# A change to a kernel

A Trainium2 kernel in Tile. Each change is traced through the code before it is run; then its result is given, and at the end why.

## The inputs

From the reference program:

~~~python
kernel_name = 'mk_decoder_postln_d1_seqx_r4_3c0ffb'
~~~

The reference program's inputs, by name, type and shape:

~~~text
x: float32 [16, 512, 256]
ctx_512: float32 [16, 64, 128]
L0_attn_pre_norm_w: float32 [256]
L0_attn_in_proj_w: float32 [768, 256]
L0_attn_short_w: float32 [768, 1, 3]
L0_attn_short_b: float32 [768]
L0_attn_log_poles: float32 [256, 16, 1]
L0_attn_residues: float32 [256, 16]
L0_attn_D_skip: float32 [256]
L0_attn_out_proj_w: float32 [256, 256]
L0_attn_post_norm_w: float32 [256]
L0_attn_l1_w: float32 [672, 256]
L0_attn_l2_w: float32 [672, 256]
L0_attn_l3_w: float32 [256, 672]
L0_xattn_Wk: float32 [256, 256]
L0_xattn_bk: float32 [256]
L0_xattn_Wq: float32 [256, 256]
L0_xattn_bq: float32 [256]
L0_xattn_Wv: float32 [256, 256]
L0_xattn_bv: float32 [256]
L0_xattn_Wck: float32 [128, 256]
L0_xattn_bck: float32 [256]
L0_xattn_Wcq: float32 [256, 256]
L0_xattn_bcq: float32 [256]
L0_xattn_Wcv: float32 [128, 256]
L0_xattn_bcv: float32 [256]
L0_xattn_Wp: float32 [256, 256]
L0_xattn_bp: float32 [256]
L0_ffn_U1: float32 [256, 64]
L0_ffn_V1: float32 [64, 1024]
L0_ffn_b1: float32 [1024]
L0_ffn_U2: float32 [1024, 64]
L0_ffn_V2: float32 [64, 256]
L0_ffn_b2: float32 [256]
~~~

## The kernel

This version passes the check below. Parts that the changes do not touch are left out, as marked.

~~~python
from contextlib import ExitStack
import concourse.bass as bass
import concourse.tile as tile
from concourse import mybir
from concourse._compat import with_exitstack
from concourse.masks import make_identity
F32 = mybir.dt.float32
I32 = mybir.dt.int32
AF = mybir.ActivationFunctionType
ALU = mybir.AluOpType
AX = mybir.AxisListType
PSUM = bass.MemoryType.PSUM
DRAM = bass.MemoryType.DRAM
P = 128
NEG = -1.0e30
HEADS = 16
HD = 16
SLOT = 32
VS = 17
VA = HEADS * VS + SLOT - VS + 1
HOLD = 1
FULL = (P, P)
SLOT_OF = (1, 0, 2, 3)
class Buf:
    def __init__(self, cls):
        self.cls, self.seen, self.left, self.slot, self.t = cls, [], 0, None, None
class View(Buf):
    def __init__(self, cls, shape):
        self.shape, self.tile_ = shape, None
        super().__init__(cls)
    @property
    def t(self):
        return self.shape(self.tile_)
    @t.setter
    def t(self, tile_):
        self.tile_ = tile_
class Op:
    def __init__(self, n, engines, cost, lat, prio, fn):
        self.n, self.engines, self.cost, self.lat, self.prio, self.fn = n, engines, cost, lat, prio, fn
        self.deps, self.users, self.bufs = set(), [], []
        self.ready, self.start, self.end, self.engine = 0.0, None, None, None
        self.tiling, self.urgent = FULL, False
# ... lines 43 to 50 stand in the diff
        o.tiling, o.urgent = tiling, urgent
        self.ops.append(o)
        o.deps.update(after)
        o.bufs.extend(holds)
        for items, writes in ((r, False), (w, True)):
            for item in items:
                b, part = item if isinstance(item, tuple) else (item, None)
                for p2, o2, w2 in b.seen:
                    if (writes or w2) and o2 is not o and (part is None or p2 is None or part == p2):
                        o.deps.add(o2)
                b.seen.append((part, o, writes))
# ... lines 62 to 68 stand in the diff
        if o.urgent or o.tiling == FULL:
            return 0
        return self.HOLD if tiling == FULL else -self.STAY / 2
    def schedule(self):
        import heapq
        for o in self.ops:
            for d in o.deps:
                d.users.append(o)
            for b in o.bufs:
                b.left += 1
        waits = {o: len(o.deps) for o in self.ops}
        free = {c: [(0.0, n) for n in range(len(ts))] for c, ts in self.tiles.items()}
        cand = {e: [] for e in self.ENGINES}
        until = dict.fromkeys(self.ENGINES, 0.0)
        events, left, done = [0.0], len(self.ops), []
        tiling = FULL
# ... lines 85 to 97 left out
        while left:
# ... lines 99 to 102 left out
            for e in self.ENGINES:
# ... lines 104 to 106 left out
                while cand[e]:
# ... lines 108 to 112 left out
                    if chosen is not None and o.prio - self.STAY >= rank:
                        break
                    if o.ready <= now and startable(o, now):
                        rank_ = o.prio + (self.change(o, tiling) if e == "PE" else 0)
                        if chosen is None or rank_ < rank:
                            chosen, rank = o, rank_
                        if e != "PE":
# ... lines 120 to 127 left out
                if e == "PE" and o.tiling != tiling:
                    o.empty = self.EMPTY[tiling[1]]
                    tiling = o.tiling
# ... lines 131 to 133 left out
                o.end = until[e] + o.lat
# ... lines 135 to 147 left out
                for u in o.users:
                    waits[u] -= 1
                    u.ready = max(u.ready, o.end if u.engines == [e] and not o.lat else o.end + self.CROSS)
# ... lines 151 to 153 left out
    def emit(self):
        for o in self.schedule():
            for b in o.bufs:
                b.t = self.tiles[b.cls][b.slot[1]]
            o.fn(o.engine)
@with_exitstack
def decoder_layer(
    ctx: ExitStack,
    tc: tile.TileContext,
    x: bass.AP,
    cross: bass.AP,
    pre_w: bass.AP,
    in_wT: bass.AP,
    conv_w: bass.AP,
    conv_b: bass.AP,
    poles: bass.AP,
    resid: bass.AP,
    skip: bass.AP,
    out_wT: bass.AP,
    post_w: bass.AP,
    l1T: bass.AP,
    l2T: bass.AP,
    l3T: bass.AP,
    wq: bass.AP,
    bq: bass.AP,
    wk: bass.AP,
    bk: bass.AP,
    wv: bass.AP,
    bv: bass.AP,
    wcq: bass.AP,
    bcq: bass.AP,
    wck: bass.AP,
    bck: bass.AP,
    wcv: bass.AP,
    bcv: bass.AP,
    wp: bass.AP,
    bp: bass.AP,
    u1: bass.AP,
    v1: bass.AP,
    b1: bass.AP,
    u2: bass.AP,
    v2: bass.AP,
    b2: bass.AP,
    out: bass.AP,
):
    nc = tc.nc
    B, T, D = x.shape
    TC, CC = cross.shape[1:]
    KD = D // P
    NT = T // P
    NZ = 3 * KD
    NS = poles.shape[2]
# ... lines 206 to 208 left out
    RANK, DFF = v1.shape
    NH = DFF // P
    G = HEADS * SLOT // P
    HPG = HEADS // G
    assert T == 512 and D == 256 and TC == 64 and CC == P and B <= 32 and FE == P // NT
    const = ctx.enter_context(tc.tile_pool(name="const", bufs=1))
    dram = ctx.enter_context(tc.tile_pool(name="dram", bufs=1, space=DRAM))
    ident = const.tile([P, P], F32, name="ident")
    make_identity(nc, ident)
    mask_qk = const.tile([P, P], F32, name="mask_qk")
    nc.gpsimd.memset(mask_qk, 0.0)
    nc.gpsimd.affine_select(
        out=mask_qk, in_=mask_qk, compare_op=ALU.is_ge, fill=NEG, base=0,
        pattern=[[-1, P]], channel_multiplier=1,
# ... lines 223 to 230 stand in the diff
        return [home.tile(shape, F32, name=f"{name}{k}") for k in range(n)]
    def pe(n):
        return 0.005 + 0.00167 * n
    def tiled(n):
        return 0.005 + 0.00167 * n
    def dve(n):
        return 0.16 + n / 960.0
    def act(n, bias=False):
        return 0.18 + n / 1200.0 + (0.12 if bias else 0.0)
    def pool_(n):
        return 0.2 + n / 470.0
    TR = 0.44
    ROWS4, ROWS2, COLS4, COLS2, BOTH = (SLOT, P), (P // 2, P), (P, SLOT), (P, P // 2), (P // 2, SLOT)
    def copy(e, dst, src):
        if e == "DVE":
            nc.vector.tensor_copy(dst, src)
        else:
            nc.scalar.copy(dst, src)
    def rsqrt_op(small, col, scl, eps, prio, cs=slice(0, NT)):
        def fn(e):
            st = small.t[:, cs, :]
            nc.gpsimd.tensor_scalar(st[:, :, 8:9], st[:, :, col : col + 1], scl, eps, ALU.mult, ALU.add)
            nc.gpsimd.tensor_tensor(st[:, :, 8:9], st[:, :, 8:9], mhalf[:, cs].unsqueeze(2), ALU.pow)
        plan.op("POOL", 1.4, fn, prio, r=[small], w=[(small, "r")])
    def rms_ops(x, prio):
        sq, junk = Buf("small"), Buf("junk")
        for c in range(NT):
            plan.op(
                "ACT", act(D) + 0.2,
                lambda e, c=c: nc.scalar.activation(
                    junk.t, x.t[:, c, :], AF.Square, accum_out=sq.t[:, c, 0:1]
                ),
                prio, r=[(x, c)], w=[(sq, c), junk],
# ... lines 264 to 277 stand in the diff
            ps = Buf("mm")
            def tr(e, k=k, ps=ps):
                for c in range(NT):
                    nc.tensor.transpose(ps.t[:, bass.ts(c, P)], view(src.t)[:, c, bass.ts(k, P)], ident)
            plan.op("PE", TR, tr, prio, r=[src], w=[ps])
            plan.op(
                "ACT DVE", (act(T), dve(T)), lambda e, k=k, ps=ps: copy(e, dst.t[:, k, :], ps.t), prio,
                r=[ps], w=[(dst, k)],
            )
        return dst
    R8 = 8
    NR = D // HPG
    with ExitStack() as front:
        fp_ = front.enter_context(tc.tile_pool(name="front", bufs=1))
# ... lines 292 to 304 stand in the diff
        inw = fp_.tile([P, KD, 3 * D], F32, name="inw")
        prew = fp_.tile([P, KD], F32, name="prew")
        cw = fp_.tile([P, NZ, 3], F32, name="cw")
        cb = fp_.tile([P, NZ], F32, name="cb")
        xv = fp_.tile([P, D, NT * B], F32, name="xv")
        lprow = dram.tile([D, NS], F32, name="lprow")
        near = fp_.tile([P, (D + 1) * NS], F32, name="near")
        nc.gpsimd.memset(near[:, D * NS :], 0.0)
# ... lines 313 to 334 stand in the diff
        XV, HPAD, NEAR, INW, CW, LP, W = (Buf("none") for _ in range(7))
        pool["none"] = [None] * 7
        marks = []
        def at_seq(b):
            return marks[b : b + 1] if b >= 0 else ()
        def load_in(dst, src, prio, w, after=()):
            plan.op("SP", 0.4, lambda e: nc.sync.dma_start(out=dst, in_=src), prio, w=w, lat=4.0, after=after)
        def project(b):
            pr = b * 100
            x_ = View("x", lambda t: t.rearrange("p (c d) -> p c d", c=NT))
            plan.op(
                "SP", 0.4,
                lambda e: nc.sync.dma_start(out=x_.t, in_=x[b].rearrange("(c p) d -> p c d", p=P)), pr - 1000,
                w=[x_], lat=4.0, after=at_seq(b - 3),
            )
            if b == 0:
                load_in(prew, pre_w, -900, [(INW, "p")])
                for k in range(KD):
                    load_in(inw[:, k, :], in_wT[bass.ts(k, P), :], -900, [(INW, k)])
                load_in(cw, conv_w, -890, [(CW, 0)])
                load_in(cb, conv_b, -890, [(CW, 1)])
                for k in range(KD):
                    plan.op(
                        "DVE", 0.9,
                        lambda e, k=k: nc.vector.tensor_scalar(
                            inw[:, k, :], inw[:, k, :], prew[:, k : k + 1], None, ALU.mult
                        ),
# ... lines 362 to 368 stand in the diff
            for m in (2, 4, 3, 5, 0, 1):
                ps, t = Buf("mm"), Buf("row")
                def mm(e, m=m, ps=ps):
                    for k in range(KD):
# ... lines 373 to 379 stand in the diff
                        t.t, ps.t, AF.Identity, bias=cb[:, m : m + 1], scale=cw[:, m, 2:3]
                    ),
                    pr + 10, r=[ps, CW], w=[t],
                )
                for lag in (1, 2):
                    plan.op(
                        "DVE", dve(T) + 0.05,
                        lambda e, m=m, lag=lag, ps=ps, t=t: nc.vector.scalar_tensor_tensor(
                            t.t[:, lag:], ps.t[:, 0 : T - lag], cw[:, m, 2 - lag : 3 - lag], t.t[:, lag:],
                            ALU.mult, ALU.add,
                        ),
                        pr + 10, r=[ps], w=[t],
                    )
                zs[m] = t
                if m < KD:
                    plan.op(
                        "SP", 0.4,
                        lambda e, m=m, t=t: nc.sync.dma_start(out=gates[b][:, bass.ts(m, T)], in_=t.t), pr,
                        r=[t], lat=3.0,
                    )
            for k in range(KD):
                plan.op(
                    "POOL", 1.3,
                    lambda e, a=zs[KD + k], c=zs[2 * KD + k]: nc.gpsimd.tensor_tensor(a.t, a.t, c.t, ALU.mult),
                    pr, r=[zs[2 * KD + k]], w=[zs[KD + k]],
                )
            for k in range(KD):
# ... lines 407 to 410 left out
                plan.op("PE", TR, tr, pr, r=[zs[KD + k]], w=[ps])
                plan.op(
                    "ACT DVE", (1.04, 1.04),
                    lambda e, k=k, ps=ps: copy(
                        e, xv[:, bass.ts(k, P), b :: B].rearrange("p d j -> p j d"),
                        ps.t.rearrange("p (j d) -> p j d", j=NT),
                    ),
                    pr, r=[ps], w=[(XV, (b, k))],
                )
        for b in range(B):
            project(b)
        for k, (dst, src) in enumerate(((lp, poles), (rs, resid))):
            load_in(dst[:, :, 0:NS], src, 100 + k, [(LP, k)], at_seq(0))
        load_in(sk, skip, 102, [(LP, 2)], at_seq(0))
        load_in(lprow.rearrange("(k p) n -> p k n", p=P), poles, 110, [(NEAR, "row")], at_seq(1))
        plan.op(
            "SP", 0.4,
            lambda e: nc.sync.dma_start(
                out=near[:, 0 : D * NS],
                in_=lprow.rearrange("d n -> (d n)").unsqueeze(0).to_broadcast([P, D * NS]),
            ),
            110, r=[(NEAR, "row")], w=[(NEAR, n) for n in range(8)], lat=9.0,
        )
        ps = Buf("mm")
        def turn_poles(e, ps=ps):
            for n, src in enumerate((lp, rs)):
                for c in range(HPG):
                    cols = ident.rearrange("p (q c r) -> p q c r", c=HPG, r=R8)[:, :, c, :]
                    for k in range(KD):
                        nc.tensor.matmul(
                            ps.t[bass.ts(c, SLOT), bass.ts(n * KD + k, NR // KD)], src[:, k, :], cols,
                            start=True, stop=True,
                        )
        plan.op("PE", 1.5, turn_poles, 170, r=[LP], w=[ps])
        for n, t in enumerate((lpT, rsT)):
            plan.op(
                "DVE", 0.25, lambda e, n=n, t=t, ps=ps: nc.vector.tensor_copy(t, ps.t[:, bass.ts(n, NR)]), 170,
                r=[ps], w=[(LP, f"T{n}")],
            )
        for k in range(KD):
            h = Buf("h")
            for n in range(NS):
                ee = Buf("e")
                plan.op(
                    "ACT", 0.36,
                    lambda e, k=k, n=n, ee=ee: nc.scalar.activation(
                        ee.t, steps, AF.Exp, scale=lp[:, k, n : n + 1]
                    ),
                    160, r=[(LP, 0)], w=[ee],
# ... lines 460 to 472 stand in the diff
                r=[h], w=[(HPAD, k)], lat=3.0,
            )
        plan.op(
            "SP", 0.4, lambda e: nc.sync.dma_start(out=hpad[D : D + 1, :], in_=zero_row), 160, w=[(HPAD, KD)],
            lat=3.0,
        )
        for n in range(8):
            plan.op(
                "ACT", 0.75,
                lambda e, n=n: nc.scalar.activation(
                    near[:, bass.ts(n, T)], near[:, bass.ts(n, T)], AF.Exp, scale=back
# ... lines 484 to 554 stand in the diff
                    pc, r=[(LP, "T0")], w=[(far, r)],
# ... lines 556 to 587 stand in the diff
                for par in range(2):
# ... lines 589 to 598 stand in the diff
        parts_ = [0]
        def fetch(dst, src):
            parts_[0] += 1
            n = parts_[0]
            load_in(dst, src, 450, [(W, n)], at_seq(min(2 + n // 4, B - 2)))
        def load(src, shape, name):
            t = weights.tile(shape, F32, name=name)
            fetch(t, src)
            return t
        def rows(src, name):
            return load(src.rearrange("(k p) f -> p k f", p=P), [P, src.shape[0] // P, src.shape[1]], name)
        def heads_in(src, kk, dst):
            flat = Buf("row")
            parts_[0] += 1
            n = parts_[0]
            plan.op(
                "SP", 0.4, lambda e: nc.sync.dma_start(out=flat.t, in_=src[bass.ts(kk, P), :]), 450, w=[flat],
                lat=4.0, after=at_seq(2 + n // 4),
            )
            plan.op(
                "POOL", 0.8,
                lambda e: nc.gpsimd.tensor_copy(
                    dst, flat.t.rearrange("p (h s) -> p h s", s=SLOT)[:, :, 1 : 1 + HD]
# ... lines 622 to 624 left out
        def slotted(parts, k, name):
            t = weights.tile([P, k, HEADS, SLOT], F32, name=name)
            if len(parts) == 1:
                nc.gpsimd.memset(t, 0.0)
            for src, at in parts:
                for kk in range(k):
                    heads_in(src, kk, t[:, kk, :, at : at + HD])
            return t.rearrange("p k h s -> p k (h s)")
        def slotted_bias(parts, name):
            t = weights.tile([P, G], F32, name=name)
            nc.gpsimd.memset(t, 0.0)
            for src, at in parts:
                for r in range(HPG):
                    rows_at = r * SLOT + at
                    fetch(t[rows_at : rows_at + HD, :], src[r * SLOT + 1 : r * SLOT + 1 + HD, :])
# ... lines 640 to 648 left out
        for n in range(2):
            for r in range(HPG):
                at = n * HPG * HD + r * HD
                fetch(bk_s[at : at + HD, :], bk[r * SLOT + 1 : r * SLOT + 1 + HD, n::2])
# ... lines 653 to 660 left out
        for k in range(KD):
            for wt in (w_l1, w_l2):
                plan.op(
                    "POOL", 2.0,
                    lambda e, k=k, wt=wt: nc.gpsimd.tensor_scalar(
                        wt[:, k, :], wt[:, k, :], postw[:, k : k + 1], None, ALU.mult
# ... lines 667 to 673 left out
        for n in range(2):
            half = bass.ts(n, RANK)
# ... lines 676 to 683 left out
        for par in range(2):
# ... lines 685 to 694 left out
        for n, src in enumerate((bv, bcv)):
# ... lines 696 to 702 left out
        bvb, ps = Buf("row"), Buf("mm")
        plan.op(
            "DVE", 0.4,
            lambda e: nc.vector.tensor_copy(
                bvb.t[:, 0 : KD * P].rearrange("p (k n) -> p k n", k=KD),
                bvt[:, 0, :].unsqueeze(2).to_broadcast([P, KD, P]),
# ... lines 709 to 716 left out
        plan.op("PE", 0.9, bias_mm, 900, r=[W, bvb], w=[ps])
        plan.op(
            "DVE", 0.4, lambda e: nc.vector.tensor_tensor(bias_p, ps.t[:, 0:D], bias_p, ALU.add), 900, r=[ps, W]
        )
        ctxT = weights.tile([CC, B * TC], F32, name="ctxT")
        cflat = cross.rearrange("b k c -> (b k) c")
        for n in range(B * TC // P):
            ct, ps_ = Buf("row"), Buf("mm")
            plan.op(
                "SP", 0.4, lambda e, n=n, ct=ct: nc.sync.dma_start(out=ct.t[:, 0:CC], in_=cflat[bass.ts(n, P), :]),
                900, w=[ct], lat=3.0, after=at_seq(4 + n),
            )
            plan.op(
                "PE", 0.15, lambda e, ct=ct, ps_=ps_: nc.tensor.transpose(ps_.t[:, 0:CC], ct.t[:, 0:CC], ident),
                900, r=[ct], w=[ps_],
            )
            plan.op(
                "ACT DVE", (0.3, 0.3), lambda e, n=n, ps_=ps_: copy(e, ctxT[:, bass.ts(n, P)], ps_.t[:, 0:CC]), 900,
# ... lines 735 to 739 left out
    psum = ctx.enter_context(tc.tile_pool(name="ps", bufs=1, space=PSUM, reuse_waits="tile"))
    scale = 1.0 / float(HD) ** 0.5
    pool = {
        "scores": tiles(psum, "scores", 1, [P, HPG, T]),
        "av": tiles(psum, "av", 1, [P, T]),
        "mm": tiles(psum, "mm", 3, [P, T]),
        "xt": tiles(kept, "xt", 5, [P, NT, D]),
        "yt": tiles(kept, "yt", 1, [P, KD, T]),
        "gate": tiles(kept, "gate", 1, [P, KD * T]),
        "y1": tiles(kept, "y1", 1, [P, NT, D]),
        "xT": tiles(kept, "xT", 3, [P, KD, T]),
        "gT": tiles(kept, "gT", 1, [P, NF, T]),
        "gE": tiles(kept, "gE", 1, [P, P]),
        "row": tiles(kept, "row", 6, [P, T]),
        "q": tiles(kept, "q", 11, [P, T]),
        "keys": tiles(kept, "keys", 5, [P, TC + T]),
        "kcs": tiles(kept, "kcs", 2, [P, 2, G, TC]),
        "ctx2": tiles(kept, "ctx2", 2, [CC, 2, TC]),
        "va": tiles(kept, "va", 2, [P, NT, VA]),
        "vc": tiles(kept, "vc", 2, [P, HEADS // 2, SLOT]),
        "maxes": tiles(kept, "maxes", 2, [P, NT, HPG, SLOT]),
        "ex": tiles(kept, "ex", 3, [P, HPG * T]),
        "nd": tiles(kept, "nd", 3, [P, 2, T]),
        "sums": tiles(kept, "sums", 2, [P // 2, P]),
        "dn": tiles(dram, "dn", 2, [2 * HPG, SLOT, 2, T]),
        "di": tiles(dram, "di", 2, [2 * HPG, 2, T]),
        "dk": tiles(dram, "dk", 2, [2 * HPG, SLOT, T]),
        "junk": tiles(kept, "junk", 1, [P, D]),
        "small": tiles(kept, "small", 8, [P, NT, 10]),
    }
    for t in pool["va"]:
        nc.gpsimd.memset(t, 0.0)
        nc.gpsimd.memset(t[:, :, 0 : HEADS * VS : VS], 1.0)
    for t in pool["vc"]:
        nc.gpsimd.memset(t, 0.0)
        nc.gpsimd.memset(t[:, :, 0:1], 1.0)
    for par in range(2):
        fixed = pool["row"][par]
        nc.gpsimd.memset(fixed, 0.0)
        nc.vector.tensor_scalar(fixed, fixed, first_rows[par], None, ALU.add)
        for t in pool["dk"]:
# ... lines 781 to 787 stand in the diff
    gelus_pe = [[] for _ in range(B + 3)]
    exps_pe = [[] for _ in range(B + 3)]
    def layernorm_ops(x, prio, at_once=NT):
        for c0 in range(0, NT, at_once):
            small, cs = Buf("small"), slice(c0, c0 + at_once)
            for c in range(c0, c0 + at_once):
                def stats(e, c=c, small=small):
                    nc.vector.bn_stats(small.t[:, c, 0:6], x.t[:, c, :])
                    nc.vector.bn_aggr(small.t[:, c, 6:8], small.t[:, c, 0:6])
                plan.op("DVE", 0.6, stats, prio, r=[(x, c)], w=[(small, c)])
            rsqrt_op(small, 7, 1.0, 1e-5, prio, cs)
            def shift(e, small=small, cs=cs):
                st = small.t[:, cs, :]
                nc.gpsimd.tensor_scalar(st[:, :, 9:10], st[:, :, 6:7], -1.0, None, ALU.mult)
                nc.gpsimd.tensor_tensor(st[:, :, 9:10], st[:, :, 9:10], st[:, :, 8:9], ALU.mult)
            plan.op("POOL", 0.5, shift, prio, w=[small])
            for c in range(c0, c0 + at_once):
                def norm(e, c=c, small=small):
                    st = small.t
                    nc.scalar.activation(
                        x.t[:, c, :], x.t[:, c, :], AF.Identity, bias=st[:, c, 9:10], scale=st[:, c, 8:9]
                    )
                plan.op("ACT", act(D, True) + 0.05, norm, prio, r=[small], w=[(x, c)])
    def to_tokens(xT, w, res, prio):
        for cp in range(NT // 2):
            ps = Buf("mm")
            for cc in range(2):
                for k in range(KD):
                    def mm(e, cp=cp, cc=cc, k=k, ps=ps):
                        nc.tensor.matmul(
                            ps.t[:, bass.ts(cc, D)], xT.t[:, k, bass.ts(2 * cp + cc, P)], w[:, k, :],
                            start=(k == 0), stop=(k == KD - 1),
                        )
                    plan.op("PE", pe(D), mm, prio, r=[xT], w=[ps])
            add_op(ps, res, res, cp, prio)
    def add_op(ps, src, dst, cp, prio):
        def fn(e):
            sl = slice(2 * cp, 2 * cp + 2)
            nc.vector.tensor_tensor(
                dst.t[:, sl, :], ps.t.rearrange("p (c d) -> p c d", c=2), src.t[:, sl, :], ALU.add
            )
        w = [(dst, 2 * cp), (dst, 2 * cp + 1)]
        plan.op("DVE", dve(T), fn, prio, r=[ps] + ([] if src is dst else [src]), w=w)
    def add_row(x, row, prio):
        def fn(e):
            nc.gpsimd.tensor_tensor(x.t, x.t, row.unsqueeze(1).to_broadcast([P, NT, D]), ALU.add)
        plan.op("POOL", pool_(NT * D), fn, prio, w=[x])
    def first_block(b, after):
# ... lines 836 to 851 stand in the diff
            plan.op(
                "POOL", pool_(T),
                lambda e, k=k: nc.gpsimd.tensor_tensor(
                    yt.t[:, k, :], yt.t[:, k, :], gate.t[:, bass.ts(k, T)], ALU.mult
                ),
                p0 - 100, r=[gate], w=[(yt, k)],
            )
        y1 = Buf("y1")
        for cp in range(NT // 2):
            ps = Buf("mm")
            for cc in range(2):
                for k in range(KD):
                    def outp(e, cp=cp, cc=cc, k=k, ps=ps):
                        nc.tensor.matmul(
                            ps.t[:, bass.ts(cc, D)], yt.t[:, k, bass.ts(2 * cp + cc, P)], outw[:, k, :],
                            start=(k == 0), stop=(k == KD - 1),
                        )
                    plan.op("PE", pe(D), outp, p0, r=[(yt, k)], w=[ps], after=after)
            add_op(ps, x_, y1, cp, p0)
        sq = rms_ops(y1, p0)
        for cp in range(NT // 2):
            sl = slice(2 * cp, 2 * cp + 2)
            plan.op(
                "POOL", pool_(T),
                lambda e, sl=sl: nc.gpsimd.tensor_tensor(x_.t[:, sl, :], x_.t[:, sl, :], y1.t[:, sl, :], ALU.add),
                p0, r=[(y1, 2 * cp), (y1, 2 * cp + 1)], w=[(x_, 2 * cp), (x_, 2 * cp + 1)],
            )
        scale_ops(y1, sq, p0, "ACT")
        zT = transposed(y1, lambda t: t, p0)
        gT = Buf("gT")
        for f in range(NF):
            halves = []
            for w in (w_l1, w_l2):
                ps = Buf("mm")
                for k in range(KD):
# ... lines 887 to 890 left out
                    gelus_pe[b].append(plan.op("PE", pe(T), mm, p1 - k, r=[(zT, k)], w=[ps]))
                    if f == HOLD:
# ... lines 893 to 895 left out
            ge = Buf("row")
# ... lines 897 to 901 left out
            plan.op(
                "DVE", dve(T),
                lambda e, f=f, pb=pb, ge=ge: nc.vector.tensor_tensor(
                    gT.t[:, f, :], pb.t, ge.t, ALU.mult
# ... lines 906 to 908 left out
        ps, ge, gE = Buf("mm"), Buf("row"), Buf("gE")
        def mm_e(e, ps=ps):
# ... lines 911 to 917 left out
        gelus_pe[b].append(plan.op("PE", 0.88, mm_e, p1, r=[zT], w=[ps], tiling=COLS4))
# ... lines 919 to 923 left out
        plan.op(
            "DVE", dve(P),
            lambda e, ps=ps, ge=ge: nc.vector.tensor_tensor(gE.t, ps.t[:, P : 2 * P], ge.t[:, 0:P], ALU.mult), p1,
            r=[ps, ge], w=[gE],
        )
        for cp in range(NT // 2):
# ... lines 930 to 943 left out
    def attention(b, x_):
        p0, p1, p3 = (b - 1) * 1000 + 600, b * 1000, (b + 1) * 1000 + 250
        xT = transposed(x_, lambda t: t, p0)
# ... lines 947 to 970 left out
        if b % 2 == 0:
# ... lines 972 to 980 left out
            plan.op(
# ... lines 982 to 986 left out
                p0, r=[ps], w=[kcs_of[-1]],
            )
        kcs = kcs_of[-1]
        twice, ps = Buf("ctx2"), Buf("mm")
# ... lines 991 to 1004 left out
        for half in range(2):
            part = bass.ts(half, TC)
            plan.op(
                "ACT DVE", (act(P), dve(P)),
                lambda e, half=half, part=part, ps=ps: copy(
# ... lines 1010 to 1069 left out
        def maxima(g):
            if g % 2 == 0:
                mxs[g] = mxs[g + 1] = Buf("maxes")
            q, kk, mx, par = qs[g], keys[g], mxs[g], g % 2
            ps_ = p1+10*g-50
            for use in (((1, TC), (0, TC)), ((2, TC), (3, None)), ((3, 0),)):
# ... lines 1076 to 1083 left out
                def mm(e, use=use, sc=sc):
                    at = 0
# ... lines 1086 to 1095 left out
                def mx_op(e, use=use, sc=sc):
# ... lines 1097 to 1103 left out
                    else:
                        at = (TC if i == 2 else 0) + i * P
# ... lines 1106 to 1121 left out
        def shifted(g):
# ... lines 1123 to 1127 left out
            for gg in range(g, g + 2):
                q = qs[gg]
                qas[gg], cqas[gg] = Buf("q"), Buf("q")
                for row, dst in ((self_rows[gg % 2], qas[gg]), (cross_rows[gg % 2], cqas[gg])):
                    plan.op(
                        "DVE", dve(T) + 0.05,
                        lambda e, row=row, dst=dst, q=q: nc.vector.scalar_tensor_tensor(
# ... lines 1135 to 1138 left out
        def sums(g0):
# ... lines 1140 to 1147 left out
            for uses in fills:
                sc, ex = Buf("scores"), Buf("ex")
                kqs = {g: (keys[g], qas[g]) for g, _ in uses}
                def mm(e, uses=uses, sc=sc):
                    at = 0
# ... lines 1153 to 1161 left out
                    "PE", sum(tiled(T - j * P) for _, j in uses), mm, p1 + 13,
# ... lines 1163 to 1171 left out
                at = 0
                for g, j in uses:
                    n = T - j * P
                    plan.op(
                        "POOL", 0.65,
                        lambda e, ex=ex, at=at: nc.gpsimd.affine_select(
                            out=ex.t.rearrange("p (r n) -> p r n", r=HPG)[:, :, at : at + P],
                            in_=ex.t.rearrange("p (r n) -> p r n", r=HPG)[:, :, at : at + P],
                            compare_op=ALU.is_ge, fill=0.0, base=0,
                            pattern=[[0, HPG], [1, P]], channel_multiplier=-1,
# ... lines 1182 to 1213 left out
                "PE", tiled(T) + 0.05, cm, p1 + 13, r=[kcs, cqas[g], cqas[g + 1]], w=[sc], tiling=(SLOT, P // 2),
# ... lines 1215 to 1223 left out
        def cross_sums(g):
            ex, pb_ = exc[g], p1 + 10 * g + 30
            cavs = [Buf("mm"), Buf("mm")]
            def cwm(e):
                for r in range(HPG):
                    for half in range(2):
                        part = bass.ts(half, TC)
# ... lines 1231 to 1234 left out
            plan.op("PE", tiled(T) + 0.05, cwm, pb_ - 6, r=[vc, ex], w=cavs, tiling=BOTH)
# ... lines 1236 to 1326 left out
    def ffn(b, x_):
        last = b == B - 1
        window, before = B + 1 if last else min(b + 3, B), len(x_.seen)
# ... lines 1330 to 1334 left out
        ps, pT = Buf("mm"), Buf("row")
# ... lines 1336 to 1341 left out
        for fp in range(NH // 2):
            hp = [Buf("mm"), Buf("mm")]
            def hm(e, fp=fp, hp=hp):
                for s in range(2):
                    half = bass.ts(s, RANK)
                    nc.tensor.matmul(hp[s].t, v1_s[half, bass.ts(fp, P)], pT.t[half, :], start=True, stop=True)
            gelus_pe[window].append(plan.op("PE", tiled(T), hm, p3, r=[pT], w=hp, tiling=ROWS2))
# ... lines 1349 to 1364 left out
            plan.op("PE", tiled(T), qm, p3 - 1, r=hT, w=[acc], tiling=COLS2)
        qT = Buf("row")
        plan.op("ACT DVE", (act(T), dve(T)), lambda e: copy(e, qT.t, acc.t), p3, r=[acc], w=[qT])
        for cp in range(NT // 2):
# ... lines 1369 to 1388 left out
    for b in range(B):
        x_ = first_block(b, begun)
# ... lines 1391 to 1416 left out
def kernel(**inputs):
# ... lines 1418 to 1421 left out
    at = {k[len("L0_attn_"):]: v for k, v in a.items() if k.startswith("L0_attn_")}
# ... lines 1423 to 1476 left out
~~~

## The check

Each version is built for the chip and then run in the instruction-level simulator with its race detector on. The run must end, and the outputs must be finite and agree with the reference within bounds. A version can fail by a data race, a semaphore race, a deadlock, NaN or inf, wrong values, a read of memory that it has not written, or a refusal by the build. The simulator fills memory that was never written with NaN and refuses most reads of bytes that still belong to an earlier tile. Tile gives a tile its slot at its first write; tiles of one tag take their slots in the order in which the code first writes them, while other ready work may be reordered; a deadlock over slots is found when the kernel is built. The race detector takes semaphore waits and drains, with what follows from them, as order. Queue order serves between TensorE's matmuls and transposes, except in the row-tile case below; on another engine it does not order a compute instruction's write after an earlier compute instruction's read, whatever the distance. It also counts as data races, when nothing orders them, two engines on one PSUM bank and 32-partition quadrant, reads included; two matmuls from different row tiles of one tiling mode into one bank and quadrant; and two Pool instructions in which different Q7 cores both read or both write the same 16 partitions, the cores being counted from each operand's start partition. A wait on an engine's compute instruction covers its earlier compute instructions. Most reads of SBUF or PSUM bytes last written under another tensor's name are refused, padding included.

## Change 1, to the kernel above

~~~diff
--- before.py
+++ after.py
@@ -43,8 +43,9 @@
 class Plan:
     ENGINES = ("PE", "DVE", "ACT", "POOL", "SP")
     CROSS = 0.18
-    def __init__(self, tiles):
+    def __init__(self, tiles, hold=0, stay=0):
         self.tiles, self.ops = tiles, []
+        self.HOLD, self.STAY = hold, stay
     EMPTY = {P: 0.215, P // 2: 0.16, P // 4: 0.145}
     def op(self, engines, cost, fn, prio, r=(), w=(), lat=0.0, after=(), tiling=FULL, urgent=False, holds=()):
         o = Op(len(self.ops), engines.split(), cost, lat, prio, fn)
@@ -62,7 +63,6 @@
                 if b not in o.bufs:
                     o.bufs.append(b)
         return o
-    HOLD, STAY = 1000, 1000
     def change(self, o, tiling):
         if o.tiling == tiling:
             return -self.STAY if tiling != FULL else 0
@@ -223,8 +223,9 @@
     )
     mhalf = const.tile([P, NT], F32, name="mhalf")
     nc.gpsimd.memset(mhalf, -0.5)
-    hpad = dram.tile([D + 1, P], F32, name="hpad")
-    yconv = dram.tile([NT, B, D, P], F32, name="yconv")
+    HB = P // 2
+    hpad = dram.tile([D + 1, HB], F32, name="hpad")
+    yconv = dram.tile([2, NT, B, D, HB], F32, name="yconv")
     gates = dram.tile([B, P, KD * T], F32, name="gates")
     weights = ctx.enter_context(tc.tile_pool(name="weights", bufs=1))
     def tiles(home, name, n, shape):
@@ -264,14 +265,14 @@
             )
         rsqrt_op(sq, 0, 1.0 / D, 1e-6, prio)
         return sq
-    def scale_ops(x, sq, prio, on="DVE"):
+    def scale_ops(x, sq, prio, on):
         for c in range(NT):
             def fn(e, c=c):
-                if e == "DVE":
-                    nc.vector.tensor_scalar(x.t[:, c, :], x.t[:, c, :], sq.t[:, c, 8:9], None, ALU.mult)
+                if e == "POOL":
+                    nc.gpsimd.tensor_scalar(x.t[:, c, :], x.t[:, c, :], sq.t[:, c, 8:9], None, ALU.mult)
                 else:
                     nc.scalar.activation(x.t[:, c, :], x.t[:, c, :], AF.Copy, scale=sq.t[:, c, 8:9])
-            plan.op(on, 0.4 if on == "DVE" else act(D, True), fn, prio, r=[sq], w=[(x, c)])
+            plan.op(on, pool_(D) if on == "POOL" else act(D, True), fn, prio, r=[sq], w=[(x, c)])
     def transposed(src, view, prio, dst=None):
         dst = dst or Buf("xT")
         for k in range(KD):
@@ -292,13 +293,14 @@
         fps = front.enter_context(tc.tile_pool(name="psf", bufs=1, space=PSUM))
         pool = {
             "mm": tiles(fps, "fmm", 8, [P, T]),
-            "x": tiles(fp_, "fx", 11, [P, R8 * P]),
-            "row": tiles(fp_, "frow", 9, [P, T]),
-            "state": tiles(fp_, "state", 2, [P, R8, HPG * B]),
+            "x": tiles(fp_, "fx", 10, [P, R8 * P]),
+            "row": tiles(fp_, "frow", 8, [P, T]),
+            "state": tiles(fp_, "state", 2, [P, R8, 2 * NT * B]),
+            "far": tiles(fp_, "far", 2, [P, R8, HB]),
             "small": tiles(fp_, "fsmall", 4, [P, NT, 10]),
             "junk": tiles(fp_, "fjunk", 1, [P, D]),
-            "h": tiles(fp_, "h", 1, [P, P]),
-            "e": tiles(fp_, "e", 2, [P, P]),
+            "h": tiles(fp_, "h", 1, [P, HB]),
+            "e": tiles(fp_, "e", 2, [P, HB]),
             "tmp": tiles(fp_, "tmp", 1, [P, R8, B]),
         }
         plan = Plan(pool)
@@ -313,22 +315,33 @@
         lp = fp_.tile([P, KD, SLOT], F32, name="lp")
         rs = fp_.tile([P, KD, SLOT], F32, name="rs")
         sk = fp_.tile([P, KD], F32, name="sk")
-        zero_row = fp_.tile([1, P], F32, name="zero_row")
+        zero_row = fp_.tile([1, HB], F32, name="zero_row")
         nc.gpsimd.memset(zero_row, 0.0)
         nc.gpsimd.memset(lp, 0.0)
         nc.gpsimd.memset(rs, 0.0)
         lpT = fp_.tile([P, NR], F32, name="lpT")
         rsT = fp_.tile([P, NR], F32, name="rsT")
         aT = fp_.tile([P, NR], F32, name="aT")
-        ramp_i = fp_.tile([P, P], I32, name="ramp_i")
-        steps = fp_.tile([P, P], F32, name="steps")
-        ramp = fp_.tile([P, P], F32, name="ramp")
+        ramp_i = fp_.tile([P, HB], I32, name="ramp_i")
+        steps = fp_.tile([P, HB], F32, name="steps")
+        ramp = fp_.tile([P, HB], F32, name="ramp")
+        tri = fp_.tile([P, HB], F32, name="tri")
+        nc.gpsimd.memset(tri, 1.0)
+        for n in range(2):
+            half = bass.ts(n, HB)
+            nc.gpsimd.affine_select(
+                out=tri[half, :], in_=tri[half, :], compare_op=ALU.is_ge, fill=0.0, base=HB - 1,
+                pattern=[[-1, HB]], channel_multiplier=-1,
+            )
         back = fp_.tile([P, 1], F32, name="back")
-        nc.gpsimd.iota(ramp_i, pattern=[[-1, P]], base=P - 1, channel_multiplier=0)
+        nc.gpsimd.iota(ramp_i, pattern=[[-1, HB]], base=HB - 1, channel_multiplier=0)
         nc.vector.tensor_copy(steps, ramp_i)
         nc.vector.tensor_scalar(ramp, steps, 1.0, None, ALU.add)
         back_i = fp_.tile([P, 1], I32, name="back_i")
-        nc.gpsimd.iota(back_i, pattern=[[0, 1]], base=P - 1, channel_multiplier=-1)
+        for n in range(2):
+            nc.gpsimd.iota(
+                back_i[bass.ts(n, HB), :], pattern=[[0, 1]], base=HB - 1, channel_multiplier=-1
+            )
         nc.vector.tensor_copy(back, back_i)
         for t in pool["state"]:
             nc.gpsimd.memset(t[:, :, 0:B], 0.0)
@@ -362,7 +375,7 @@
                         -900, r=[(INW, "p")], w=[(INW, k)],
                     )
             sq = rms_ops(x_, pr - 120)
-            scale_ops(x_, sq, pr - 120)
+            scale_ops(x_, sq, pr - 120, "POOL")
             xT = transposed(x_, lambda t: t, pr - 120, View("x", lambda t: t.rearrange("p (k n) -> p k n", k=KD)))
             marks.append(plan.ops[-1])
             zs = {}
@@ -373,7 +386,7 @@
                         nc.tensor.matmul(
                             ps.t, inw[:, k, bass.ts(m, P)], xT.t[:, k, :], start=(k == 0), stop=(k == KD - 1)
                         )
-                plan.op("PE", KD * pe(T), mm, pr + 10, r=[xT, INW], w=[ps])
+                plan.op("PE", KD * pe(T), mm, pr + 10, r=[xT, INW], w=[ps], holds=[t])
                 plan.op(
                     "ACT", act(T, True),
                     lambda e, m=m, ps=ps, t=t: nc.scalar.activation(
@@ -460,13 +473,13 @@
                 )
                 def add(e, k=k, n=n, ee=ee, h=h):
                     if n == 0:
-                        nc.vector.tensor_scalar(h.t[:, 0:P], ee.t, rs[:, k, n : n + 1], None, ALU.mult)
+                        nc.vector.tensor_scalar(h.t, ee.t, rs[:, k, n : n + 1], None, ALU.mult)
                     else:
                         nc.vector.scalar_tensor_tensor(
-                            h.t[:, 0:P], ee.t, rs[:, k, n : n + 1], h.t[:, 0:P], ALU.mult, ALU.add
+                            h.t, ee.t, rs[:, k, n : n + 1], h.t, ALU.mult, ALU.add
                         )
                     if n == NS - 1:
-                        nc.vector.tensor_tensor(h.t[:, P - 1 : P], h.t[:, P - 1 : P], sk[:, k : k + 1], ALU.add)
+                        nc.vector.tensor_tensor(h.t[:, HB - 1 : HB], h.t[:, HB - 1 : HB], sk[:, k : k + 1], ALU.add)
                 plan.op("DVE", 0.32, add, 160, r=[ee, (LP, 1), (LP, 2)], w=[h])
             plan.op(
                 "SP", 0.4, lambda e, k=k, h=h: nc.sync.dma_start(out=hpad[bass.ts(k, P), :], in_=h.t), 160,
@@ -484,71 +497,71 @@
                 ),
                 170, w=[(NEAR, n)],
             )
-        plan.op("ACT", 0.4, lambda e: nc.scalar.activation(aT, lpT, AF.Exp, scale=float(P)), 170, r=[(LP, "T0")], w=[(NEAR, "a")])
+        plan.op("ACT", 0.4, lambda e: nc.scalar.activation(aT, lpT, AF.Exp, scale=float(HB)), 170, r=[(LP, "T0")], w=[(NEAR, "a")])
         for blk in range(NR // R8):
             pc = 5000 + blk * 100
             d0 = blk * R8 * HPG
             toes = []
-            for c in range(HPG):
-                toe = View("x", lambda t: t.rearrange("p (d u) -> p d u", u=P))
-                def load_toe(e, toe=toe, at=d0 + c * R8):
-                    hp = hpad[at : at + R8, :]
-                    src = bass.AP(hp.tensor, hp.offset, [[1, P], [1, R8 * P]])
-                    nc.sync.dma_start(out=toe.t.rearrange("p d u -> p (d u)"), in_=src)
-                early = blk * HPG + c < 5
+            for cp in range(HPG // 2):
+                toe = View("x", lambda t: t.rearrange("p (d u) -> p d u", u=HB))
+                def load_toe(e, toe=toe, at=d0 + cp * 2 * R8):
+                    hp = hpad[at : at + 2 * R8, :]
+                    for n in range(2):
+                        src = bass.AP(hp.tensor, hp.offset, [[1, HB], [1, 2 * R8 * HB]])
+                        nc.sync.dma_start(out=toe.t[bass.ts(n, HB)].rearrange("p d u -> p (d u)"), in_=src)
+                early = blk * HPG // 2 + cp < 5
                 plan.op(
-                    "SP", 0.4, load_toe, pc - 50, r=[HPAD], w=[toe], lat=4.0,
-                    after=at_seq(4 + c if early else B - 1),
+                    "SP", 1.0, load_toe, pc - 50, r=[HPAD], w=[toe], lat=4.0,
+                    after=at_seq(4 + 2 * (blk * HPG // 2 + cp) if early else B - 1),
                 )
                 plan.op(
-                    "POOL", 1.35,
-                    lambda e, toe=toe: nc.gpsimd.affine_select(
-                        out=toe.t, in_=toe.t, compare_op=ALU.is_ge, fill=0.0, base=P - 1,
-                        pattern=[[0, R8], [-1, P]], channel_multiplier=-1,
+                    "POOL", pool_(2 * R8 * HB),
+                    lambda e, toe=toe: nc.gpsimd.tensor_tensor(
+                        toe.t, toe.t, tri.unsqueeze(1).to_broadcast([P, 2 * R8, HB]), ALU.mult
                     ),
                     pc - 50, w=[toe],
                 )
                 toes.append(toe)
-            ps, st = Buf("mm"), Buf("state")
-            far = View("x", lambda t: t.rearrange("p (r u) -> p r u", u=P))
+            pss, st = [Buf("mm"), Buf("mm")], Buf("state")
+            far = Buf("far")
             for rr in range(0, R8, 2):
-                def near_mm(e, rr=rr, ps=ps, d0=d0):
+                def near_mm(e, rr=rr, pss=pss, d0=d0):
                     for r in range(rr, rr + 2):
                         for c in range(HPG):
                             d = d0 + c * R8 + r
-                            nc.tensor.matmul(
-                                ps.t[bass.ts(c, SLOT), bass.ts(r, (NT - 1) * B)],
-                                near[:, d * NS : d * NS + SLOT], xv[:, d, 0 : (NT - 1) * B],
-                                start=True, stop=True,
-                            )
-                plan.op("PE", 0.25, near_mm, pc, r=[XV, NEAR], w=[ps], tiling=COLS4)
-            def evac_state(e, ps=ps, st=st, blk=blk):
-                n = (NT - 1) * B
-                nc.vector.tensor_tensor(
-                    st.t[:, :, B:], ps.t[:, 0 : R8 * n].rearrange("p (r n) -> p r n", n=n),
-                    rsT[:, bass.ts(blk, R8)].unsqueeze(2).to_broadcast([P, R8, n]), ALU.mult,
-                )
-            plan.op("DVE", 0.6, evac_state, pc, r=[ps, (LP, "T1")], w=[st])
-            for j in range(2, NT):
+                            for n in range(2):
+                                half = bass.ts(n, HB)
+                                nc.tensor.matmul(
+                                    pss[n].t[bass.ts(c, SLOT), bass.ts(r, NT * B)],
+                                    near[half, d * NS : d * NS + SLOT], xv[half, d, :], start=True, stop=True,
+                                )
+                plan.op("PE", 0.45, near_mm, pc, r=[XV, NEAR], w=pss, tiling=BOTH, holds=[st])
+            for n in range(2):
+                def evac_state(e, n=n, ps=pss[n], st=st, blk=blk):
+                    cols = (NT - n) * B
+                    at = NT * B if n == 0 else B
+                    nc.vector.tensor_tensor(
+                        st.t[:, :, at : at + cols], ps.t.rearrange("p (r n) -> p r n", r=R8)[:, :, 0:cols],
+                        rsT[:, bass.ts(blk, R8)].unsqueeze(2).to_broadcast([P, R8, cols]), ALU.mult,
+                    )
+                plan.op("DVE", 0.7, evac_state, pc, r=[pss[n], (LP, "T1")], w=[(st, n)])
+            for j in range(2, 2 * NT):
+                before, at = ((j - 1) % 2 * NT + (j - 1) // 2) * B, (j % 2 * NT + j // 2) * B
+                def step(e, before=before, at=at, st=st, blk=blk, tmp=None):
+                    eng = nc.vector if e == "DVE" else nc.gpsimd
+                    eng.tensor_tensor(
+                        tmp.t, st.t[:, :, before : before + B],
+                        aT[:, bass.ts(blk, R8)].unsqueeze(2).to_broadcast([P, R8, B]), ALU.mult,
+                    )
+                    eng.tensor_tensor(st.t[:, :, at : at + B], st.t[:, :, at : at + B], tmp.t, ALU.add)
                 tmp = Buf("tmp")
                 plan.op(
-                    "POOL", 0.5,
-                    lambda e, j=j, tmp=tmp, st=st, blk=blk: nc.gpsimd.tensor_tensor(
-                        tmp.t, st.t[:, :, bass.ts(j - 1, B)],
-                        aT[:, bass.ts(blk, R8)].unsqueeze(2).to_broadcast([P, R8, B]), ALU.mult,
-                    ),
-                    pc, r=[st, (NEAR, "a")], w=[tmp],
-                )
-                plan.op(
-                    "POOL", 0.5,
-                    lambda e, j=j, tmp=tmp, st=st: nc.gpsimd.tensor_tensor(
-                        st.t[:, :, bass.ts(j, B)], st.t[:, :, bass.ts(j, B)], tmp.t, ALU.add
-                    ),
-                    pc, r=[tmp], w=[st],
+                    "DVE POOL", (0.6, 1.0), lambda e, step=step, tmp=tmp: step(e, tmp=tmp), pc,
+                    r=[(NEAR, "a")], w=[st, tmp],
                 )
             for r in range(R8):
                 plan.op(
-                    "ACT", 0.36,
+                    "ACT", 0.3,
                     lambda e, r=r, far=far, blk=blk: nc.scalar.activation(
                         far.t[:, r, :], ramp, AF.Exp, scale=lpT[:, blk * R8 + r : blk * R8 + r + 1]
                     ),
@@ -556,32 +569,38 @@
                 )
             ys = [Buf("mm") for _ in range(HPG)]
             for c in range(HPG):
-                def toe_mm(e, c=c, ys=ys, toe=toes[c], d0=d0):
+                def toe_mm(e, c=c, ys=ys, toes=toes, d0=d0):
+                    for rp in range(R8 // 2):
+                        for n in range(2):
+                            cc = (c + 2 * n) % HPG
+                            half = bass.ts(n, HB)
+                            for par in range(2):
+                                r = par * R8 // 2 + rp
+                                nc.tensor.matmul(
+                                    ys[cc].t[bass.ts(par, 64), n * 256 + rp * HB : n * 256 + (rp + 1) * HB],
+                                    xv[half, d0 + cc * R8 + r, :], toes[cc // 2].t[half, cc % 2 * R8 + r, :],
+                                    start=(rp == 0 and c < 2), stop=False, skip_group_check=True,
+                                )
+                plan.op("PE", 0.6, toe_mm, pc + 10, r=[XV] + toes, w=ys, tiling=(HB, HB))
+            for n in range(2):
+                def far_mm(e, n=n, ys=ys, st=st, far=far):
                     for rp in range(R8 // 2):
                         for par in range(2):
                             r = par * R8 // 2 + rp
-                            nc.tensor.matmul(
-                                ys[c].t[bass.ts(par, 64), bass.ts(rp, P)], xv[:, d0 + c * R8 + r, :],
-                                toe.t[:, r, :], start=(rp == 0), stop=False, skip_group_check=True,
-                            )
-                plan.op("PE", 0.9, toe_mm, pc + 10, r=[XV, toes[c]], w=[ys[c]], tiling=COLS2)
-            for par in range(2):
-                def far_mm(e, par=par, ys=ys, st=st, far=far):
-                    for rp in range(R8 // 2):
-                        r = par * R8 // 2 + rp
-                        for c in range(HPG):
-                            part = slice(c * SLOT, c * SLOT + NS)
-                            nc.tensor.matmul(
-                                ys[c].t[bass.ts(par, 64), bass.ts(rp, P)], st.t[part, r, :], far.t[part, r, :],
-                                start=False, stop=True, skip_group_check=True,
-                            )
-                plan.op("PE", 0.65, far_mm, pc + 10, r=[st, far], w=ys, tiling=(SLOT, P // 2))
+                            for c in range(HPG):
+                                part = slice(c * SLOT, c * SLOT + NS)
+                                nc.tensor.matmul(
+                                    ys[c].t[bass.ts(par, 64), n * 256 + rp * HB : n * 256 + (rp + 1) * HB],
+                                    st.t[part, r, bass.ts(n, NT * B)], far.t[part, r, :],
+                                    start=False, stop=True, skip_group_check=True,
+                                )
+                plan.op("PE", 0.95, far_mm, pc + 10, r=[st, far], w=ys, tiling=(SLOT, P // 2))
             for c in range(HPG):
-                o = View("row", lambda t: t.rearrange("p (q u) -> p q u", u=P))
+                o = View("row", lambda t: t.rearrange("p (q u) -> p q u", u=HB))
                 plan.op(
                     "ACT DVE", (act(T), dve(T)),
                     lambda e, c=c, o=o, ys=ys: copy(
-                        e, o.t, ys[c].t.rearrange("p (q u) -> p q u", u=P)[:, :, ::-1]
+                        e, o.t, ys[c].t.rearrange("p (q u) -> p q u", u=HB)[:, :, ::-1]
                     ),
                     pc + 10, r=[ys[c]], w=[o],
                 )
@@ -589,10 +608,10 @@
                     plan.op(
                         "ACT", 0.1,
                         lambda e, c=c, o=o, par=par, d0=d0: nc.scalar.dma_start(
-                            out=yconv.rearrange("j b d t -> (j b) d t")[
-                                :, d0 + c * R8 + par * R8 // 2 : d0 + c * R8 + (par + 1) * R8 // 2, :
+                            out=yconv.rearrange("n j b d t -> (j b) n d t")[
+                                :, :, d0 + c * R8 + par * R8 // 2 : d0 + c * R8 + (par + 1) * R8 // 2, :
                             ],
-                            in_=o.t[bass.ts(par, 64)],
+                            in_=o.t[bass.ts(par, 64)].rearrange("p (n q) u -> p n q u", n=2),
                         ),
                         pc + 10, r=[o], lat=3.0,
                     )
@@ -781,7 +800,7 @@
             nc.sync.dma_start(out=t[bass.ts(par, HPG), HD:, :], in_=fixed[0 : HPG * HD, :])
     for t in pool["maxes"]:
         nc.gpsimd.memset(t, 0.0)
-    plan = Plan(pool)
+    plan = Plan(pool, 1000, 1000)
     mlp_pe = [[] for _ in range(B + 3)]
     gelus = [[] for _ in range(B + 3)]
     exps = [[] for _ in range(B + 3)]
@@ -836,16 +855,17 @@
         p0, p1, p2 = (b - 2) * 1000 + 300, (b - 1) * 1000 + 100, (b - 1) * 1000 + 150
         yt, gate, x_ = Buf("yt"), Buf("gate"), Buf("xt")
         def load_y(e, k):
-            nc.sync.dma_start(
-                out=yt.t[:, k, :].rearrange("p (j t) -> p j t", j=NT),
-                in_=yconv[:, b, bass.ts(k, P), :].rearrange("j p t -> p j t"),
-            )
+            for n in range(2):
+                nc.sync.dma_start(
+                    out=yt.t[:, k, :].rearrange("p (j n t) -> p j n t", n=2, t=HB)[:, :, n],
+                    in_=yconv[n, :, b, bass.ts(k, P), :].rearrange("j p t -> p j t"),
+                )
         def load_g(e):
             nc.sync.dma_start(out=gate.t, in_=gates[b])
         def load_x(e):
             nc.sync.dma_start(out=x_.t, in_=x[b].rearrange("(c p) d -> p c d", p=P))
         for k in range(KD):
-            plan.op("SP", 0.1, lambda e, k=k: load_y(e, k), p0 - 500, w=[(yt, k)], lat=4.0)
+            plan.op("SP", 1.0, lambda e, k=k: load_y(e, k), p0 - 500, w=[(yt, k)], lat=4.0)
         plan.op("SP", 0.1, load_g, p0 - 500, w=[gate], lat=4.0)
         plan.op("SP", 0.1, load_x, p0 - 500, w=[x_], lat=4.0)
         for k in range(KD):
~~~

### Trace

1. The hunks in order.
- `Plan` takes `hold`, `stay`; the class constants go. The front plan gets 0, 0 and the second plan 1000, 1000.
- `HB = 64`; `hpad` becomes [257, 64], `yconv` [2, 4, B, 256, 64].
- `scale_ops` gains a POOL branch, used in `project`.
- Pools: `x` 11→10, `row` 9→8, `state` [P, 8, 8B], new `far` 2×[P, 8, 64], `h`, `e` narrowed.
- New `tri`; `ramp`, `steps` narrowed; `back_i` built per half.
- `holds=[t]` on the projection matmul; `h` and `aT` use HB.
- `load_toe`: two DMAs; the mask is now a multiply by `tri`.
- `near_mm`: two banks, tiling BOTH; `evac_state` twice; `step` on DVE or POOL.
- `toe_mm`, `far_mm`, the copy and the `yconv` store are re-indexed.
- `load_y` issues two DMAs.

2. Constants. G = 16·32/128 = 4, HPG = 4, NR = 64, 8 blocks, d0 = 32·blk. `near` is processed as 8 chunks of 512, so D·NS = 4096 and NS = 16. The old `toe_mm` wrote 64 partitions from `xv[:, d, :]`, so NT·B = 64 and B = 16.

3. Space. `state` grows from 8·64·4 = 2 KiB to 4 KiB per tile (+4 KiB), `far` adds 4 KiB, `x` loses 4 KiB, `row` 2 KiB. The narrowed `h`, `e`, `ramp_i`, `steps`, `ramp` save 6·256 B and `tri` adds 256 B. Net growth is under 1 KiB. The total cannot be formed, since the weights are partly left out. PSUM per block needs 2 + 4 of the 8 `mm` tiles.

4. Does `load_toe` stay inside written `hpad`? The pattern `[[1, HB], [1, 2 * R8 * HB]]` reaches offset + 63 + 1023. The last trip is blk 7, cp 1, at = 240: 15360 + 1086 = 16446, below 257·64 = 16448. Row 256 is written from `zero_row`, rows 0–255 from `h`. `r=[HPAD]` orders the loads after those stores. The view is [128, 16, 64] = 1024 elements, equal to the `x` tile. `at_seq` runs 4, 6, 8, 10, 12, all below 16. Five early tiles leave five of ten `x` slots for projections, which use two each.

5. Is the multiply safe where the select was? The masked entries are the next row's `h` values or zeros, all finite, so the product is 0. `tri[p, u]` is 1 where 63 − p − u ≥ 0, provided p counts from the slice's start. The Trainium skill does not say whether the channel index of `iota` or `affine_select` is relative. The lines use `base=HB - 1` for both halves, which is right under the relative reading.

6. Pool core rule. `affine_select` on `tri[64:128]` counts cores from partition 64, so core 0 touches partitions 64–79, where the `memset` used core 4. This is a write followed by a read and write of the same tile, and Tile places the dependency. The later multiply reads `tri` over 128 partitions, after that write. A both-read conflict between the half select and the multiply is covered by the same read-after-write wait. The two `iota` calls write disjoint halves. POOL `tensor_scalar` in `scale_ops` has SBUF operands starting at partition 0, the form used at `wt[:, k, :]`, and no PSUM is touched.

7. `near_mm`. Half n contracts 64 tokens: `near[half, d*16 : d*16+32]` against `xv[half, d, :]`, output [32, 64] at `bass.ts(r, 64)`, r = 7 ending at column 512. The row tiles write different banks, `pss[0]` and `pss[1]`. Each matmul is `start=True, stop=True`, with nothing accumulating. With `back` = 63 − p per half, `pss[n]` column j·B + b is the contribution of 64-token chunk 2j + n.

8. State layout. The slot of the state entering chunk m = 2j + n is (n·4 + j)·B.
- n = 0: `at` = 64, `cols` = 64. The contribution of chunk 2j goes to slot 4 + j, chunk 2j + 1. Correct.
- n = 1: `at` = 16, `cols` = 48. The contribution of chunk 2j + 1 goes to slot j + 1, chunk 2j + 2. Correct.
- Columns 0–15 stay at the `memset` zero and are never rewritten; 16–63 and 64–127 are written before reading.
- `step`: j = 2 gives before 64, at 16; j = 3 before 16, at 80; j = 7 before (0·4 + 3)·16 = 48, at (4 + 3)·16 = 112, ending at 128. The decay `aT` = exp(64·lp) matches the chunk length. `w=[st, tmp]` chains the steps after both evacuations.

9. `toe_mm` flags. Bank `ys[cc]`, cc = (c + 2n) % 4:
- c = 0: n = 0 → ys0 columns 0–255; n = 1 → ys2 columns 256–511.
- c = 1: ys1 low, ys3 high.
- c = 2: ys2 low, ys0 high. c = 3: ys3 low, ys1 high.
`start` is set only at rp = 0 for c < 2, once per par, so once per bank and quadrant pair, on the first matmul there. The Trainium skill's page "PSUM — Partial Sum Buffer" states that such a start clears the bits of the whole bank on the written quadrants and that later groups on disjoint columns overwrite. All ops carry `w=ys`, so emission order is c = 0..3, then `far_mm`, which adds where the bits are set. Values come out as the Toeplitz term plus the far term.

10. Do two row tiles meet in one bank? Within one op the halves use cc and cc + 2. Across ops ys0 is written by rows 0–63 in c = 0 and rows 64–127 in c = 2, both in tiling (64, 64), both on partitions 0–63 and 64–127. ys2 gets rows 64–127 in c = 0 and rows 0–63 in c = 2; ys1 and ys3 repeat this between c = 1 and c = 3. The check counts two matmuls from different row tiles of one mode into one bank and quadrant as a race, and queue order does not serve across row tiles. The same PSUM page reports this pairing as a collision that software must synchronise.

11. Is there a wait between c = 0 and c = 2? Tile gives two TensorE instructions on one tensor queue order only. A wait could come indirectly, through another engine that waited on c = 0's matmuls. All four ops read `XV` and both `toes`, which were ready before c = 0; c = 1 adds only the first writes of ys1 and ys3, whose waits concern earlier readers. No printed line drains TensorE; `o.empty` is set to `self.EMPTY[tiling[1]]` only when `o.tiling != tiling`, and all four ops share (64, 64). Its use is left out. The separation by 16 matmuls of c = 1 is distance, which the detector does not take as order. The pair is unordered from blk 0 on.

12. Remaining places. `far_mm` keeps row tile c on `ys[c]`, in mode (32, 64). The `yconv` store maps partition j·B + b, columns (n, q, u), to channel par·4 + q, matching r = par·4 + rp. `load_y` places token j·128 + n·64 + t, consistent with step 8. `holds=[t]` takes the row slot earlier and is released by the same users.

13. Weighing. Bounds, state indices and accumulation flags close. Space is uncertain but nearly unchanged. The half-slice `iota` reading is an open point on values, met later than a race report. The row-tile pair in `toe_mm` on ys0 and ys2 occurs on every schedule in the first block with no wait printed. The forecast is a PSUM data race between c = 0 and c = 2.

Verdict before the run: it fails with a data race (chance of passing: 36 in 100).

### Result

The version failed with a data race.

~~~text
PsumBankConflict: PSUM bank conflict (core 0): PE WRITE(fmm3_87) and the earlier PE WRITE(fmm3_87) both use PSUM bank 3, partitions 0-31, and nothing orders them: the earlier instruction is PE instruction #553 and engine PE is only synchronized with PE instructions through #468. PSUM collision: two Tensor Engine matmuls from different row tiles (stationary operands at SBUF partitions 64 and 0, tiling mode 64x64) write the same PSUM bank quadrant (partitions 0-63 and 0-63) without ordering. The PE array runs different row tiles of one tiling mode concurrently; on trn2 this is NRT error 1004 (PSUM_COLLISION) at 4 or more fp32 columns per matmul and silently wrong sums at 1-2 columns.
Prior Instruction I-1566 :  PE Matmult out=[dt.float32@fmm3_87_set+448:[[512, 64], [1, 64]]] in=[dt.float32@fx9_101_set+65728:[[1024, 64], [1, 64]], dt.float32@xv_127_set+1049792:[[16384, 64], [1, 64]]] start_tensor_calc=False stop_tensor_calc=False tile_size=(64, 64) tile_position=(64, 0) 
Current Instruction I-1587 :  PE Matmult wait:S[DMAHW1_49]>=128 out=[dt.float32@fmm3_87_set:[[512, 64], [1, 64]]] in=[dt.float32@fx9_101_set:[[1024, 64], [1, 64]], dt.float32@xv_127_set+1024:[[16384, 64], [1, 64]]] start_tensor_calc=False stop_tensor_calc=False tile_size=(64, 64) tile_position=(0, 0) 
~~~

## Trying a fix

Steps 10 and 11 found this fault. fmm3_87 is `ys[2]`: I-1566, xv channel 19, is c = 0's n = 1 write at column 448, row tile 64; I-1587, channel 16, is c = 2's n = 0 write at column 0, row tile 0.

~~~diff
--- before.py
+++ after.py
@@ -571,28 +571,24 @@
             for c in range(HPG):
                 def toe_mm(e, c=c, ys=ys, toes=toes, d0=d0):
-                    for rp in range(R8 // 2):
+                    for r in range(R8):
                         for n in range(2):
                             cc = (c + 2 * n) % HPG
                             half = bass.ts(n, HB)
-                            for par in range(2):
-                                r = par * R8 // 2 + rp
-                                nc.tensor.matmul(
-                                    ys[cc].t[bass.ts(par, 64), n * 256 + rp * HB : n * 256 + (rp + 1) * HB],
-                                    xv[half, d0 + cc * R8 + r, :], toes[cc // 2].t[half, cc % 2 * R8 + r, :],
-                                    start=(rp == 0 and c < 2), stop=False, skip_group_check=True,
-                                )
+                            nc.tensor.matmul(
+                                ys[cc].t[bass.ts(n, 64), bass.ts(r, HB)],
+                                xv[half, d0 + cc * R8 + r, :], toes[cc // 2].t[half, cc % 2 * R8 + r, :],
+                                start=(r == 0), stop=False, skip_group_check=True,
+                            )
                 plan.op("PE", 0.6, toe_mm, pc + 10, r=[XV] + toes, w=ys, tiling=(HB, HB))
             for n in range(2):
                 def far_mm(e, n=n, ys=ys, st=st, far=far):
-                    for rp in range(R8 // 2):
-                        for par in range(2):
-                            r = par * R8 // 2 + rp
-                            for c in range(HPG):
-                                part = slice(c * SLOT, c * SLOT + NS)
-                                nc.tensor.matmul(
-                                    ys[c].t[bass.ts(par, 64), n * 256 + rp * HB : n * 256 + (rp + 1) * HB],
-                                    st.t[part, r, bass.ts(n, NT * B)], far.t[part, r, :],
-                                    start=False, stop=True, skip_group_check=True,
-                                )
+                    for r in range(R8):
+                        for c in range(HPG):
+                            part = slice(c * SLOT, c * SLOT + NS)
+                            nc.tensor.matmul(
+                                ys[c].t[bass.ts(n, 64), bass.ts(r, HB)],
+                                st.t[part, r, bass.ts(n, NT * B)], far.t[part, r, :],
+                                start=False, stop=True, skip_group_check=True,
+                            )
                 plan.op("PE", 0.95, far_mm, pc + 10, r=[st, far], w=ys, tiling=(SLOT, P // 2))
             for c in range(HPG):
@@ -608,9 +604,9 @@
                     plan.op(
                         "ACT", 0.1,
-                        lambda e, c=c, o=o, par=par, d0=d0: nc.scalar.dma_start(
-                            out=yconv.rearrange("n j b d t -> (j b) n d t")[
-                                :, :, d0 + c * R8 + par * R8 // 2 : d0 + c * R8 + (par + 1) * R8 // 2, :
+                        lambda e, c=c, o=o, n=par, d0=d0: nc.scalar.dma_start(
+                            out=yconv[n].rearrange("j b d t -> (j b) d t")[
+                                :, d0 + c * R8 : d0 + (c + 1) * R8, :
                             ],
-                            in_=o.t[bass.ts(par, 64)].rearrange("p (n q) u -> p n q u", n=2),
+                            in_=o.t[bass.ts(par, 64)] if False else o.t[bass.ts(n, 64)],
                         ),
                         pc + 10, r=[o], lat=3.0,
~~~

Output half n now sits on partitions 64n to 64n+63 and r takes 64 columns, so eight r fill a bank. Each bank and quadrant gets one row tile from `toe_mm` and one from `far_mm`, in different modes, and one start per half at r = 0. The store follows the layout. Slots and space are unchanged. The risk is an error that the race hid, in values or in the later blocks; passing is likely. Chance of passing: 82 in 100.

The patched version passed the check.

The run confirms that the patch cures the fault: `toe_mm`'s two row tiles now write different quadrants, with no wait added. Values agree after the matched store; the three edits (`toe_mm`, `far_mm` and the store) were run only together, and not on a chip. It gives up none of the split into halves. In the store, `if False else` is dead text: the first branch is never taken and should be cut. The printed code shows no second place to mend.

## Why change 1 failed

Two row tiles of one tiling mode in one bank quadrant need a wait or an explicit drain, by the check's rule and the message; TensorE queue order does not serve. Before the change, `toe_mm` contracted over all 128 partitions, a single row tile. The Trainium skill's "PSUM — Partial Sum Buffer" measures this collision per bank × quadrant but quotes AWS as forbidding it for the whole bank. Whether the pair overlaps on a chip is not settled. The patched `toe_mm` still writes each bank from both row tiles without a wait, in different quadrants: the check allows that, the quoted whole-bank wording would not if they overlapped, and the passing run does not settle it for a chip.

The trace in hindsight. Steps 9 to 11 decided it, and their table of cc and their missing wait hold. Step 11 left open the unprinted use of `o.empty`; the run shows that it gave no order. Step 11 did not foresee the DMA wait on the current matmul, which does not cover the earlier one. Step 3 could not form the space total; the build succeeded. Step 5 rested on a slice-relative channel index; the patched version keeps those lines and passes, which settles it for the simulator only.

To carry over. When a change splits a matmul's contraction into row tiles, tabulate for each PSUM bank and quadrant which row tile writes it across all ops of that tiling mode, not just within one op. Two row tiles of one tiling mode on one bank quadrant need a wait or an explicit drain between them, and intervening matmuls do not count as order for the race detector.
